# A change to a kernel

A Trainium2 kernel in raw Bass. Each change is traced through the code before it is run; then its result is given, and at the end why.

## The reference

~~~python
import numpy as np
import jax
import jax.numpy as jnp
def _softmax(x, axis=-1):
    return jax.nn.softmax(x, axis=axis)
def _gelu(x):
    return jax.nn.gelu(x, approximate=True)
def _silu(x):
    return jax.nn.silu(x)
def _sigmoid(x):
    return jax.nn.sigmoid(x)
def _layernorm(x, axis=-1, eps=1e-05):
    m = jnp.mean(x, axis=axis, keepdims=True)
    v = jnp.var(x, axis=axis, keepdims=True)
    return (x - m) / jnp.sqrt(v + eps)
def _scatter_add(tgt, idx, src, axis=0):
    return tgt.at[idx].add(src)
def _segment_sum(src, seg, n):
    return jax.ops.segment_sum(src, seg, n)
kernel_name = 'mk_xattn_ffn_d1_seqx_r4_f4103c'
def setup_inputs(seed: int=0):
    np.random.seed(seed)
    _w = jnp.asarray
    def _rec_inputs():
        import jax
        import jax.numpy as jnp
        _rk = jax.random.key(seed)
        x = -7.109e-05 + 0.9999 * jax.random.normal(jax.random.fold_in(_rk, 1), (4, 512, 512), jnp.float32)
        _lenS = 512 - jax.random.randint(jax.random.fold_in(_rk, 7), (4,), 0, max(1, 512 // 4) + 1, jnp.int32)
        _lenS2 = 512 - jax.random.randint(jax.random.fold_in(_rk, 8), (4,), 0, max(1, 512 // 4) + 1, jnp.int32)
        _ctx_512P = jax.random.normal(jax.random.fold_in(_rk, 11), (4, 16, 128), jnp.float32)
        _ctx_512c = jax.random.dirichlet(jax.random.fold_in(_rk, 511), 0.3 * jnp.ones((16,), jnp.float32), (4, 512))
        _ctx_512t = jnp.einsum('bsk,bkd->bsd', _ctx_512c, _ctx_512P)
        _ctx_512t = _ctx_512t * jax.lax.rsqrt(jnp.mean(jnp.square(_ctx_512t)) + 1e-12) * 0.953939
        ctx_512 = 2.81802e-05 + 1.00001 * (_ctx_512t + 0.3 * jax.random.normal(jax.random.fold_in(_rk, 611), (4, 512, 128), jnp.float32))
        return (x, ctx_512)
    x, ctx_512 = _rec_inputs()
    def _L0_xattn_setup():
        import jax, jax.numpy as jnp
        import numpy as np
        EPS = 1e-06
        IMAGE_DIMS = 512
        key = jax.random.key(seed)
        k1, k2, k3 = jax.random.split(key, 3)
        B, I, J, D = (16, 512, 512, 128)
        p = jax.random.normal(k1, (B, I, J), dtype=jnp.float32)
        k_v = jax.random.normal(k2, (B, J, D), dtype=jnp.float32)
        W_k = jax.random.normal(k3, (D, D), dtype=jnp.float32) * (1.0 / np.sqrt(D))
        b_k = jnp.zeros((D,), dtype=jnp.float32)
        ln_gamma = jnp.ones((J,), dtype=jnp.float32)
        ln_beta = jnp.zeros((J,), dtype=jnp.float32)
        return {'p': p, 'k_v': k_v, 'W_k': W_k, 'b_k': b_k, 'ln_gamma': ln_gamma, 'ln_beta': ln_beta}
    _L0_xattn_all = _L0_xattn_setup()
    _L0_xattn_in = {k: v for k, v in _L0_xattn_all.items() if k in ('W_k', 'b_k', 'ln_gamma', 'ln_beta')}
    del _L0_xattn_all
    def _L0_ffn_setup():
        import jax, jax.numpy as jnp
        import numpy as np
        TOP_K = 2
        key = jax.random.key(seed)
        ks = jax.random.split(key, 5)
        B, T, D, E, H = (4, 512, 512, 8, 352)
        s = 1.0 / np.sqrt(D)
        sh = 1.0 / np.sqrt(H)
        return {'x': jax.random.normal(ks[0], (B, T, D), dtype=jnp.float32), 'Wg': jax.random.normal(ks[1], (E, D), dtype=jnp.float32) * s, 'W1': jax.random.normal(ks[2], (E, H, D), dtype=jnp.float32) * s, 'W2': jax.random.normal(ks[3], (E, H, D), dtype=jnp.float32) * s, 'W3': jax.random.normal(ks[4], (E, D, H), dtype=jnp.float32) * sh}
    _L0_ffn_all = _L0_ffn_setup()
    _L0_ffn_in = {k: v for k, v in _L0_ffn_all.items() if k in ('Wg', 'W1', 'W2', 'W3')}
    del _L0_ffn_all
    return {'x': x, 'ctx_512': ctx_512, 'L0_xattn_W_k': _L0_xattn_in['W_k'], 'L0_xattn_b_k': _L0_xattn_in['b_k'], 'L0_xattn_ln_gamma': _L0_xattn_in['ln_gamma'], 'L0_xattn_ln_beta': _L0_xattn_in['ln_beta'], 'L0_ffn_Wg': _L0_ffn_in['Wg'], 'L0_ffn_W1': _L0_ffn_in['W1'], 'L0_ffn_W2': _L0_ffn_in['W2'], 'L0_ffn_W3': _L0_ffn_in['W3']}
def reference(x, ctx_512, L0_xattn_W_k, L0_xattn_b_k, L0_xattn_ln_gamma, L0_xattn_ln_beta, L0_ffn_Wg, L0_ffn_W1, L0_ffn_W2, L0_ffn_W3):
    import jax
    import jax.numpy as jnp
    def _L0_xattn_ref(p, k_v, W_k, b_k, ln_gamma, ln_beta):
        import jax, jax.numpy as jnp
        import numpy as np
        EPS = 1e-06
        IMAGE_DIMS = 512
        kv = k_v @ W_k.T + b_k
        out = jnp.einsum('bij,bjd->bid', p, kv)
        scale = IMAGE_DIMS ** (-0.5)
        sim = jnp.einsum('bid,bjd->bij', out, kv) * scale
        mu = jnp.mean(sim, axis=-1, keepdims=True)
        var = jnp.var(sim, axis=-1, keepdims=True)
        sim = (sim - mu) * jax.lax.rsqrt(var + EPS) * ln_gamma + ln_beta
        attn = jax.nn.softmax(sim, axis=-1)
        return attn
    def _L0_ffn_ref(x, Wg, W1, W2, W3):
        import jax, jax.numpy as jnp
        import numpy as np
        TOP_K = 2
        E = Wg.shape[0]
        scores = jnp.einsum('btd,ed->bte', x, Wg)
        topk_s, topk_i = jax.lax.top_k(scores, TOP_K)
        probs = jax.nn.softmax(topk_s, axis=-1)
        onehot = (topk_i[..., None] == jnp.arange(E)).astype(x.dtype)
        w = jnp.einsum('btk,btke->bte', probs, onehot)
        y = jnp.zeros_like(x)
        for e in range(E):
            h = jax.nn.silu(jnp.einsum('btd,hd->bth', x, W1[e])) * jnp.einsum('btd,hd->bth', x, W2[e])
            y = y + w[..., e:e + 1] * jnp.einsum('bth,dh->btd', h, W3[e])
        return y
    x = x + _L0_xattn_ref(_layernorm(x, axis=-1), ctx_512, L0_xattn_W_k, L0_xattn_b_k, L0_xattn_ln_gamma, L0_xattn_ln_beta)
    x = x + _L0_ffn_ref(_layernorm(x, axis=-1), L0_ffn_Wg, L0_ffn_W1, L0_ffn_W2, L0_ffn_W3)
    return x
_drawn_inputs = setup_inputs
def setup_inputs(seed=0):
    import zlib
    import numpy as np
    out = dict(_drawn_inputs(seed))
    spreads = {'L0_xattn_b_k': (0.0, 2.0),
     'L0_xattn_ln_gamma': (1.0, 0.6),
     'L0_xattn_ln_beta': (0.0, 2.0)}
    factors = {'ctx_512': 2.93, 'L0_xattn_W_k': 5.095}
    for name, (base, spread) in spreads.items():
        noise = np.random.default_rng([zlib.crc32(name.encode()), seed]).standard_normal(out[name].shape)
        drawn = base * np.exp(spread * noise) if base else spread * noise
        out[name] = jnp.asarray(drawn.astype(out[name].dtype))
    for name, factor in factors.items():
        out[name] = (out[name] * factor).astype(out[name].dtype)
    return out
~~~

## The kernel

This version passes the check below. Parts that the changes do not touch are left out, as marked.

~~~python
from contextlib import ExitStack
import numpy as np
import concourse.bass as bass
from concourse import mybir
ALU = mybir.AluOpType
ACT = mybir.ActivationFunctionType
F32, F16, BF16, I32, U32 = mybir.dt.float32, mybir.dt.float16, mybir.dt.bfloat16, mybir.dt.int32, mybir.dt.uint32
AX = mybir.AxisListType
P = 128
B, N, D = 4, 512, 512
C = 128
E, H = 8, 352
T = B * N
TPB = N // P
G = T // P
DC = D // P
HCH = [(0, 128), (128, 128), (256, 96)]
HC = len(HCH)
TOPK = 2
NT = (TOPK * T + E * (P - 1)) // P
NQ = NT + 1
ROW = D + 4
XEPS, SEPS = 1e-5, 1e-6
NTHR = T // P
# ... lines 25 to 42 stand in the diff
def wait(eng, sem, value):
    if isinstance(value, int) and value <= 0:
        return
    eng.wait_ge(sem, value)
def build(nc, x, xT, ctxT, wkT, bk, gamma, beta, wgT, w12, w3, out):
    ctx = ExitStack()
    with ctx:
        def sb(name, shape, dt=F32):
            return ctx.enter_context(nc.sbuf_tensor(name, shape, dt))
        def sem(name):
            return ctx.enter_context(nc.semaphore(name))
        bank = [ctx.enter_context(nc.psum_tensor(f"bank{i}", [P, 512], F32)) for i in range(8)]
        n_table = nc.dram_tensor("n_table", [T, ROW], F32, kind="Internal").ap()
# ... lines 56 to 60 left out
        xT_s = [stage[:, 0:DC * N], Wp[:, 0:2 * DC * N].bitcast(F32)]
# ... lines 62 to 81 left out
        nT_s = sb("nT_s", [P, 2, D])
# ... lines 83 to 85 left out
        ones16 = sb("ones16", [P, P], F16)
        iota = sb("iota", [P, P])
        thr = sb("thr", [P, NTHR])
        tok1 = sb("tok1", [P, G])
# ... lines 90 to 93 left out
        spare_a = sb("spare_a", [P, 2])
        spare_p = sb("spare_p", [1, 16])
# ... lines 96 to 102 stand in the diff
        wrs = sb("wrs", [P, E])
        wrec = sb("wrec", [P, E])
# ... lines 105 to 123 left out
        esum = sb("esum", [P, 2])
        einv = sb("einv", [P, 2])
# ... lines 126 to 134 stand in the diff
        dlt = sb("dlt", [P, G])
        edl = sb("edl", [P, G])
        wden = sb("wden", [P, G])
        wrow = sb("wrow", [P, G, 4])
        oh = sb("oh", [P, G, TOPK, E], F16)
# ... lines 140 to 151 left out
        csum = sb("csum", [P, len(GROUPS), E], F16)
        qstart = sb("qstart", [P, 1])
        sel = sb("sel", [P, NQ], F16)
        tabT = sb("tabT", [P, P], F16)
        posi = sb("posi", [P, G * TOPK], I32)
        qi = sb("qi", [P, G * TOPK], I32)
# ... lines 158 to 164 stand in the diff
        sidx = sb("sidx", [P, NQ], U32)
# ... lines 166 to 175 stand in the diff
        ng = [ng_s[:, k, :] for k in range(3)]
        nTm = [v[:, :].bitcast(F16) for v in (kvg_s, kv_s)]
        act_a = [L_s[:, k, 0:H] for k in range(2)]
        hid = [x1_s[:, k, 0:H] for k in range(2)]
        hT = [n_s[:, k, 0:HC * P].bitcast(F16).rearrange("p (k c m) -> p k (c m)", k=2, m=P) for k in range(2)]
# ... lines 181 to 185 left out
        s_const = sem("s_const")
        s_key = sem("s_key")
# ... lines 188 to 202 left out
        s_wst = sem("s_wst")
        s_zr = sem("s_zr")
        s_ups = sem("s_ups")
        s_ngam = sem("s_ngam")
        s_kvp, s_kv, s_kneg, s_kvc, s_kvjp, s_kvj = [sem(n) for n in ("s_kvp", "s_kv", "s_kneg", "s_kvc", "s_kvjp", "s_kvj")]
        s_Gp, s_G, s_op, s_o, s_ogp, s_prod, s_mp, s_msq, s_kvg = [
            sem(n) for n in ("s_Gp", "s_G", "s_op", "s_o", "s_ogp", "s_prod", "s_mp", "s_msq", "s_kvg")]
        s_dl, s_ed, s_wd, s_w1, s_w2, s_wi = [sem(n) for n in ("s_dl", "s_ed", "s_wd", "s_w1", "s_w2", "s_wi")]
        s_bn, s_mv, s_va, s_al, s_S, s_T, s_L, s_E, s_ei, s_x1 = [
            sem(n) for n in ("s_bn", "s_mv", "s_va", "s_al", "s_S", "s_T", "s_L", "s_E", "s_ei", "s_x1")]
        s_xn, s_sq, s_vr, s_rs, s_n, s_nTp, s_nT, s_scp, s_top, s_ti = [
            sem(n) for n in ("s_xn", "s_sq", "s_vr", "s_rs", "s_n", "s_nTp", "s_nT", "s_scp", "s_top", "s_ti")]
        s_r = sem("s_r")
        s_oh, s_cs, s_rank, s_cntp, s_pick, s_pos, s_rq, s_rqf, s_ohp, s_ohr, s_ohc, s_tab, s_sel, s_tabT, s_gp, s_et, s_eoff, s_esp, s_jcol = [
# ... lines 217 to 223 stand in the diff
        s_sct = sem("s_sct")
        s_yraw = sem("s_yraw")
# ... lines 226 to 235 left out
        def lag(b, i, k):
            while k > i:
                b, i = b - 1, i + TPB
            return b, i - k
        def lead(b, i, k=1):
            return (b, i + k) if i + k < TPB else (b + 1, i + k - TPB)
        def real(b):
            return 0 <= b < B
# ... lines 244 to 249 left out
        def g_of(b, i):
            return b * TPB + i
        def score_bank(g):
            return bank[2 + g % 3] if g > G - TPB else bank[7]
        def ring_free(eng, q):
            eng.wait_ge(s_eoff, 3)
            eng.wait_ge(s_op, B - 1)
            wait(eng, s_tab, min(q - 1, 2))
# ... lines 258 to 261 left out
        def _(eng):
            xrows = x.rearrange("(g p) d -> g p d", p=P)
            orows = out[0:T, :].rearrange("(g p) d -> g p d", p=P)
            nrows = n_table.rearrange("(g p) d -> g p d", p=P)
# ... lines 266 to 272 left out
            for g in range(XAHEAD - 1):
                if g == 2:
                    load_ctx(1)
                    eng.dma_start(xT_s[1], xT[1]).then_inc(s_xT[1], 16)
# ... lines 277 to 280 left out
            def slot(b, i):
                g = g_of(b, i) + XAHEAD
                if g < G:
# ... lines 284 to 291 stand in the diff
                if i == 0 and b + 3 < B and b >= 0:
                    load_ctx(b + 3)
                b1, i1 = lag(b, i, 1)
                if real(b1):
                    g = g_of(b1, i1)
                    eng.wait_ge(s_x1, g + 1)
# ... lines 298 to 312 stand in the diff
            eng.memset(ident[:, :], 0.0).then_inc(s_const, 1)
            eng.memset(below[:, :], 1.0).then_inc(s_const, 1)
            eng.memset(ones[:, :], 1.0).then_inc(s_const, 1)
            eng.memset(half[:, :], -0.5).then_inc(s_const, 1)
            eng.memset(eps_x[:, :], D * XEPS).then_inc(s_const, 1)
# ... lines 318 to 336 left out
            def scale(b, i):
                g, k = g_of(b, i), i % 2
                eng.wait_ge(s_va, g + 1)
                wait(eng, s_T, g - 1)
                eng.tensor_tensor(alpha[:, k:k + 1], va[:, k:k + 1], half[:, :], ALU.pow).then_inc(s_al, 1)
            def norm(b, i):
# ... lines 343 to 347 left out
                eng.tensor_tensor(rstd[:, k:k + 1], vr[:, k:k + 1], half[:, :], ALU.pow).then_inc(s_rs, 1)
                hold(eng, 0, (s_rs, g + 1), (s_stn[g % 4], 16 * (g // 4)), (s_nTp, g - 3))
                eng.tensor_scalar(n_t[g % 4], x_s[g], xneg[:, g % 4:g % 4 + 1], rstd[:, k:k + 1], ALU.add, ALU.mult).then_inc(s_n, 1)
            def weight_scale():
                eng.wait_ge(s_wmax, 1)
                eng.tensor_tensor(wrs[:, :], wsum[:, :], half[:, 0:1].to_broadcast([P, E]), ALU.pow).then_inc(s_wrs, 1)
                eng.wait_ge(s_wrs, 1)
                eng.tensor_scalar(wscale[:, :], wrs[:, :], up_s[:, 0:1], None, ALU.mult).then_inc(s_wsc, 1)
            def weight_inverse():
                eng.tensor_scalar(winvh[:, :], wrs[:, :], up_s[:, 1:2], None, ALU.mult).then_inc(s_winv, 1)
# ... lines 358 to 374 stand in the diff
                wait(eng, s_ngam, 2)
                wait(eng, s_S, TPB * b)
                eng.tensor_tensor(kvg_s[:, :], kv_s[:, :], gam_s[:, :], ALU.mult).then_inc(s_kvg, 1)
# ... lines 378 to 395 stand in the diff
                if n == 13:
                    eng.wait_ge(s_mp, B)
# ... lines 398 to 400 left out
            eng.memset(minus1[:, :], -1.0).then_inc(s_ups, 1)
            eng.wait_ge(s_const, NCONST)
            eng.memset(thr[:, 0:1], -1.0).then_inc(s_ups, 1)
# ... lines 404 to 414 stand in the diff
                    return
                wait(eng, s_mTp, t - 2)
                wait(eng, s_wm, t - 2)
                eng.indirect_dma_start(out=ng[t % 3], out_offset=None, in_=n_table,
                                       in_offset=bass.IndirectOffsetOnAxis(ap=gidx[:, t:t + 1], axis=0)).then_inc(s_ng[t % 3], 16)
# ... lines 420 to 422 left out
            for g in range(G):
# ... lines 424 to 435 left out
        def _(eng):
# ... lines 437 to 456 left out
            def row_squares(b, i):
                g, k = g_of(b, i), i % 2
                eng.wait_ge(s_xn, g + 1)
                eng.wait_ge(s_x1, g + 1)
                wait(eng, s_vr, g - 1)
                wait(eng, s_sq, g)
                eng.activation(junk[:, :], x_s[g], ACT.Square, bias=xneg[:, g % 4:g % 4 + 1],
                               accum_out=ssq[:, k:k + 1]).then_inc(s_sq, 1)
            def scaled(b, i):
                g, k = g_of(b, i), i % 2
                eng.wait_ge(s_S, g + 1)
# ... lines 468 to 482 stand in the diff
                    g, k = g_of(b, i), i % 2
                    eng.wait_ge(s_L, g + 1)
# ... lines 485 to 490 stand in the diff
                bn_, in_ = lead(b, i)
# ... lines 492 to 498 stand in the diff
                if real(bn_) and i == TPB - 1:
                    scaled(bn_, in_)
                if i == 3 and real(b + 2):
                    kv_evac(b + 2)
                if i == 0 and real(b + 1):
                    kvj_evac(b + 1)
                if n == 20:
# ... lines 506 to 511 stand in the diff
                wait(eng, s_w3q, k)
                eng.activation(w3junk, W3[:, e * W3N:(e + 1) * W3N], ACT.Square, accum_out=w3sq[:, e:e + 1]).then_inc(s_w3q, 1)
            def router_exp(b):
                eng.wait_ge(s_dl, b + 1)
                cols = bass.ds(b * TPB, TPB)
                eng.activation(edl[:, cols], dlt[:, cols], ACT.Exp, scale=ROOT_D).then_inc(s_ed, 1)
            def w12_high(k, h):
                if k >= E:
                    return
                eng.wait_ge(s_wsc, 1)
                wait(eng, s_lo, 2 * k - 1)
                eng.activation(Wp[:, 2 * k * W12N + h * WH:2 * k * W12N + (h + 1) * WH], wst[k][:, h * WH:(h + 1) * WH],
                               ACT.Copy, scale=wscale[:, k:k + 1]).then_inc(s_hi, 1)
            def weight_loads(n):
# ... lines 526 to 528 left out
                if n in W3_LOAD_SLOT:
                    e = W3_ORDER[W3_LOAD_SLOT.index(n)]
                    if e < TPB:
                        for g in range(e * W3N // D, (e + 1) * W3N // D):
                            eng.wait_ge(s_xl[g], 32)
                        eng.wait_ge(s_n, (e + 1) * W3N // D)
# ... lines 535 to 537 left out
            kvj_evac(0)
            gram_copy(0)
            o_evac(0)
# ... lines 541 to 546 stand in the diff
                    wait(eng, s_bp, t - 1)
                    eng.activation(nTm[t % 2][:, 0:D], bank[5][:, :], ACT.Copy, scale=NSCALE * ROOT_D).then_inc(s_mT, 1)
            def w3_high(t, e, c):
                if PLAIN <= t < NT:
                    wait(eng, s_yp, t - 1)
                    eng.activation(w3p[t % 2][:, c * D:(c + 1) * D], W3[:, bass.ds(e * W3N + c * D, D)], ACT.Copy,
                                   scale=w3sc[:, bass.ds(e, 1)]).then_inc(s_w3h, 1)
            def tile(t):
# ... lines 555 to 575 left out
                for k in W3_SQUARES[t] if t < len(W3_SQUARES) else ():
                    w3_square(k)
                if t > 0:
# ... lines 579 to 581 left out
                    eng.activation(ym[1 - r], ybank(t - 1)[:, :], ACT.Copy, scale=wm[:, 1 - r:2 - r]).then_inc(s_y, 1)
            eng.wait_ge(s_et, 1)
            eng.wait_ge(s_tab, len(GROUPS))
            eng.wait_ge(s_winv, 2)
# ... lines 586 to 592 stand in the diff
            for t in range(NT + 1):
                tile(t)
        @block.vector
        def _(eng):
            def centre_keys(b):
                eng.wait_ge(s_kv, b + 1)
                eng.tensor_scalar(kneg[:, :], ksum[:, :], -1.0 / N, None, ALU.mult).then_inc(s_kneg, 1)
                eng.wait_ge(s_kneg, b + 1)
                eng.tensor_scalar(kv_s[:, :], kv_s[:, :], kneg[:, 0:1], None, ALU.add).then_inc(s_kvc, 1)
# ... lines 602 to 624 left out
            def classes(q):
                g0, m = GROUPS[q]
                i0 = g0 % TPB
# ... lines 628 to 632 left out
            def class_sums(q):
                g0, m = GROUPS[q]
# ... lines 635 to 637 left out
            def router(b):
                cols = bass.ds(b * TPB, TPB)
# ... lines 640 to 642 left out
            def places(q):
                g0, m = GROUPS[q]
                cols = slice(g0 * TOPK, (g0 + m) * TOPK)
                eng.wait_ge(s_rank, q + 1)
                wait(eng, s_pos, q)
                eng.tensor_tensor(pick[:, 0:m * TOPK, :].rearrange("p (g k) e -> p g k e", k=TOPK), oh[:, g0:g0 + m, :, :],
                                  bank[0][:, 0:m * E].rearrange("p (g e) -> p g e", e=E)[:, :, None, :].to_broadcast([P, m, TOPK, E]),
                                  ALU.mult).then_inc(s_pick, 1)
                eng.wait_ge(s_pick, q + 1)
                with nc.allow_low_precision(reason="whole numbers up to 16384"):
                    eng.tensor_reduce(posi[:, cols], pick[:, 0:m * TOPK, :], AX.X, ALU.add).then_inc(s_pos, 1)
# ... lines 654 to 681 stand in the diff
            def diagonal(k):
                eng.wait_ge(s_wg, k + 1)
                eng.tensor_tensor_reduce(diag[:, :], bank[5][:, P:2 * P], ident[:, :], 1.0, 0.0, ALU.mult, ALU.add,
                                         wsq[:, k:k + 1]).then_inc(s_wq, 1)
            def new_row(b, i):
                g, k = g_of(b, i), i % 2
# ... lines 688 to 690 left out
                eng.scalar_tensor_tensor(x_s[g], L_s[:, k, :], einv[:, k:k + 1], x_s[g], ALU.mult, ALU.add).then_inc(s_x1, 1)
# ... lines 692 to 702 left out
            def w12_low(k, h):
# ... lines 704 to 707 left out
                cols = slice(h * WH, (h + 1) * WH)
# ... lines 709 to 712 left out
            def slot(b, i):
# ... lines 714 to 729 left out
                b1, i1 = lag(b, i, 1)
# ... lines 731 to 739 left out
                b3, i3 = lag(b, i, 4)
                if real(b3):
                    g = g_of(b3, i3)
                    choices(b3, i3)
                    for q, (g0, m) in enumerate(GROUPS):
                        if g == g0 + m - 1:
                            classes(q)
                            if q + 1 < len(GROUPS):
                                class_sums(q)
                    if i3 == 3:
                        router(b3)
                if n == 2 * E:
                    weight_sums()
                if i == 0 and 1 < b < B:
# ... lines 754 to 767 stand in the diff
            eng.wait_ge(s_esp, 1)
            eng.tensor_tensor_reduce(espread[:, :], espread[:, :], emask[:, :], 1.0, 0.0, ALU.mult, ALU.add, jcol[:, :]).then_inc(s_jcol, 1)
            centre_keys(0)
            eng.wait_ge(s_gam, 16 * 2)
            eng.tensor_scalar(gam_s[:, :], gam_s[:, :], -1.0, None, ALU.mult).then_inc(s_ngam, 1)
# ... lines 773 to 802 stand in the diff
                              tend[:, None, :].to_broadcast([P, NQ, E]), ALU.is_ge).then_inc(s_r, 1)
            eng.wait_ge(s_gp, 1)
            eng.tensor_scalar(gidx[:, :], bank[6][:, 0:NQ], -1.0, 0.0, ALU.add, ALU.max).then_inc(s_idx, 1)
            eng.tensor_scalar(tfree[:, 0:NQ], bank[6][:, 0:NQ], 0.0, dump1[:, 0:1], ALU.is_equal, ALU.mult).then_inc(s_r, 1)
            eng.wait_ge(s_r, 6)
            eng.tensor_reduce(ecol[:, :], cmp_t, AX.X, ALU.add).then_inc(s_r, 1)
            eng.wait_ge(s_r, 7)
            eng.scalar_tensor_tensor(sidx[:, :], bank[6][:, 0:NQ], -1.0, tfree[:, 0:NQ], ALU.add, ALU.add).then_inc(s_idx, 1)
# ... lines 811 to 883 left out
        def _(eng):
            tabled = []
            def warm(moving, times, home=5):
                for _ in range(times):
                    eng.matmul(bank[home][:, P:P + moving.shape[-1]], ones16[:, :], moving, start=home != 5 or not tabled, stop=True,
                               skip_group_check=True)
# ... lines 890 to 892 left out
            def rank(q):
                g0, m = GROUPS[q]
# ... lines 895 to 910 left out
                for k in range(TOPK):
                    mm = eng.matmul(bank[0][:, 0:m * E], below[:, :], oh[:, g0:g0 + m, k, :], start=False, stop=(k == TOPK - 1))
                mm.then_inc(s_rank, 1)
            def counts():
                eng.wait_ge(s_wmax, 1)
                eng.wait_ge(s_cs, len(GROUPS) - 1)
                eng.wait_ge(s_oh, len(GROUPS))
                eng.matmul(bank[1][:, 0:E], ones16[:, :], csum[:, len(GROUPS) - 2, :], start=True, stop=False)
                for g in range(G - TPB, G):
                    for k in range(TOPK):
                        mm = eng.matmul(bank[1][:, 0:E], ones16[:, :], oh[:, g, k, :], start=False, stop=(g == G - 1 and k == TOPK - 1))
# ... lines 922 to 942 stand in the diff
                if b > 0:
                    eng.wait_ge(s_ctx[b], 16)
                eng.matmul(bank[0][:, :], wk_s[:, :], ctx_s[:, bass.ds(b * N, N)], start=True, stop=True).then_inc(s_kvp, 1)
            def turn_keys(b):
                eng.wait_ge(s_kvc, b + 1)
                wait(eng, s_msq, b)
                for c in range(TPB):
                    mm = eng.transpose(bank[1][:, c * C:(c + 1) * C], kv_s[:, c * P:(c + 1) * P], ident[:, :])
                mm.then_inc(s_kvjp, 1)
            def gram(b):
# ... lines 953 to 956 left out
                for c in range(TPB):
                    mm = eng.matmul(bank[0][:, 0:C], kvj_s[:, c, :], kvj_s[:, c, :], start=(c == 0), stop=(c == TPB - 1))
                mm.then_inc(s_Gp, 1)
            def outs(b, half_):
# ... lines 961 to 963 left out
                for c in range(2 * half_, 2 * half_ + 2):
                    mm = eng.matmul(bank[1][:, :], kvj_s[:, c, :], xT_s[b % 2][:, c * N:(c + 1) * N], start=(c == 0), stop=(c == DC - 1))
# ... lines 966 to 982 left out
            def turn_n(b, i):
                if real(b):
                    g, k = g_of(b, i), i % 2
                    eng.wait_ge(s_n, g + 1)
                    wait(eng, s_nT, g)
                    for c in range(DC):
                        mm = eng.transpose(bank[6][:, c * P:(c + 1) * P], n_t[g % 4][:, c * P:(c + 1) * P], ident[:, :])
                    mm.then_inc(s_nTp, 1)
# ... lines 991 to 994 left out
            def weight_gram(k, first, last):
                eng.wait_ge(s_w[k], 16)
                wait(eng, s_wq, k)
                for c in range(first, last):
                    w_ = upper[k][:, c * P:(c + 1) * P]
                    mm = eng.matmul(bank[5][:, P:2 * P], w_, w_, start=(c == 0), stop=(c == W12N // P - 1))
                if last == W12N // P:
                    mm.then_inc(s_wg, 1)
            def router(b, i):
                g = g_of(b, i)
                eng.wait_ge(s_nT, g + 1)
                if score_bank(g) is bank[7]:
                    eng.wait_ge(s_ti, g + 1)
                else:
                    eng.wait_ge(s_T, G)
                for c in range(DC):
                    mm = eng.matmul(score_bank(g)[:, 0:E], nT_s[:, i % 2, c * P:(c + 1) * P], wg_s[:, c, :], start=(c == 0), stop=(c == DC - 1))
                mm.then_inc(s_scp, 1)
            def drain(n):
                if n == 17:
# ... lines 1015 to 1034 stand in the diff
                if b >= B:
                    drain(n)
                    return
                b3, i3 = lag(b, i, 4)
                if real(b3):
                    router(b3, i3)
                if n == 2 * E:
                    weight_norms(n)
                if i == 2 and real(b + 1):
# ... lines 1044 to 1055 left out
                if n > GRAM_SLOTS[E - 1][-1]:
                    if n == 2 * E - 1:
                        eng.wait_ge(s_wq, E)
                    warm(ones16[:, :], WARM_SLOT)
                for k, slots in enumerate(GRAM_SLOTS):
                    if n in slots:
                        if k == E - 1 and n == slots[-1]:
                            warm_beside(WARM_SLOT // 2)
                        h, part = slots.index(n), W12N // P // len(slots)
# ... lines 1065 to 1073 stand in the diff
                if i == 2 and real(b + 1):
                    gram_outs(b + 1)
                    sims(ba, ia)
            eng.wait_ge(s_const, NCONST)
            warm(ones16[:, :], WARM_START)
            eng.wait_ge(s_key, 16 * 3)
            keys(0)
            warm(ones16[:, :], 2 * WARM_SLOT)
            turn_keys(0)
            warm(ones16[:, :], WARM_SLOT)
# ... lines 1084 to 1086 left out
            gram_outs(0)
            sims(0, 0)
            eng.wait_ge(s_cin, 16)
            batches(slot)
            eng.wait_ge(s_sel, 1)
            eng.wait_ge(s_tabT, 1)
            eng.matmul(bank[6][:, 0:NQ], tabT[:, :], sel[:, :], start=True, stop=True).then_inc(s_gp, 1)
            warm(oh[:, :, :, :].rearrange("p g k e -> p (g k e)"), WARM_GATHER, 7)
            def turn_rows(t):
                if t < NT:
                    eng.wait_ge(s_ng[t % 3], 16 * (t // 3 + 1))
                    wait(eng, s_ml, t)
                    for c in range(DC):
                        mm = eng.transpose(bank[5][:, c * P:(c + 1) * P], ng[t % 3][:, c * P:(c + 1) * P], ident[:, :])
                    mm.then_inc(s_mTp, 1)
            def up(e, which, r):
                for c in range(DC):
                    n_high, n_low = [nTm[r][:, k * D + c * P:k * D + (c + 1) * P] for k in range(2)]
                    w_high, w_low = [Wp[:, bass.ds(e * (2 * W12N) + (k * W12N + (2 * c + which) * H), H)] for k in range(2)]
                    for k, (n_, w_) in enumerate(((n_high, w_high), (n_high, w_low), (n_low, w_high))):
                        mm = eng.matmul(bank[2 * which + r][:, 0:H], n_, w_, start=(c == 0 and k == 0),
                                        stop=(c == DC - 1 and k == 2))
                return mm
            def down(t, e):
                r = t % 2
                if t < PLAIN:
                    eng.wait_ge(s_hT, t + 1)
                    wait(eng, s_y, t - 1)
                    for c, (h0, n) in enumerate(HCH):
                        mm = eng.matmul(ybank(t)[:, :], hTf[r][0:n, c * P:(c + 1) * P], W3[0:n, bass.ds(e * W3N + c * D, D)], start=(c == 0),
# ... lines 1117 to 1121 left out
                for c, (h0, n) in enumerate(HCH):
                    h_high, h_low = [hT[r][0:n, k, c * P:(c + 1) * P] for k in range(2)]
                    w_high, w_low = [w3p[r][0:n, k * W3N + c * D:k * W3N + (c + 1) * D] for k in range(2)]
                    for k, (h_, w_) in enumerate(((h_high, w_high), (h_low, w_high), (h_high, w_low))):
                        mm = eng.matmul(ybank(t)[:, :], h_, w_, start=(c == 0 and k == 0), stop=(c == HC - 1 and k == 2))
# ... lines 1127 to 1173 left out
    w1, w2, w3 = np.asarray(L0_ffn_W1), np.asarray(L0_ffn_W2), np.asarray(L0_ffn_W3)
# ... lines 1175 to 1194 left out
~~~

## The check

Each version is built for the chip and then run in the instruction-level simulator with its race detector on. The run must end, and the outputs must be finite and agree with the reference within bounds. A version can fail by a data race, a semaphore race, a deadlock, NaN or inf, wrong values, a read of memory that it has not written, or a refusal by the build. The simulator fills memory that was never written with NaN and refuses most reads of bytes that still belong to an earlier tile.

## Change 1, to the kernel above

~~~diff
--- before.py
+++ after.py
@@ -25,18 +25,19 @@
 W12N, W3N = DC * 2 * H, HC * D
 WH = W12N // 2
 EARLY = 2
-PLAIN = E
+PLAIN = E - EARLY
 XAHEAD = 6
 W3_ORDER = (4, 5, 6, 7, 0, 1, 2, 3)
 W3_LOAD_SLOT = (13, 14, 15, 16, 17, 18, 19, 20)
 W12_LOAD_SLOT = (0, 1, 3, 5, 7, 9, 11)
-W3_SQUARES = ((0,), (1,), (2,), (3,), (4,), (5, 6), (7,))
+W3_SQUARES = ((), (), (5,), (6,), (7,))
 GROUPS = ((0, 4), (4, 4), (8, 4), (12, 4))
 WARM_GATHER = 20
 WARM_ROWS = 6
 WARM_SLOT = 12
 GRAM_SLOTS = ((1,), (2,), (3, 4), (5, 6), (7, 8), (9, 10), (11, 12), (13, 14))
 WARM_START = 48
+PAIR = 2
 NSCALE = 2.0 ** 10
 ROOT_D = D ** 0.5
 WSCALE = 2.0 ** 15
@@ -96,7 +97,7 @@
         ones = sb("ones", [P, P])
         guard = sb("guard", [P, E])
         up_s = sb("up_s", [P, 3])
-        minus1 = sb("minus1", [P, TPB])
+        minus1 = sb("minus1", [P, G])
         wsq = sb("wsq", [P, E])
         diag = sb("diag", [P, P])
         wsum = sb("wsum", [P, E])
@@ -126,9 +127,6 @@
         xneg = sb("xneg", [P, 4])
         ssq = sb("ssq", [P, 2])
         vr = sb("vr", [P, 2])
-        iota16 = sb("iota16", [P, P], F16)
-        colr = sb("colr", [P, TPB * TOPK])
-        colq = sb("colq", [P, TPB * TOPK])
         rstd = sb("rstd", [P, 2])
         top = sb("top", [P, TPB, 8])
         topi = sb("topi", [P, TPB, 8], U32)
@@ -158,7 +156,7 @@
         ri = sb("ri", [P, G * TOPK], I32)
         qf = sb("qf", [P, G * TOPK], F16)
         rf = sb("rf", [P, G * TOPK], F16)
-        steps8 = sb("steps8", [P, P, TPB * TOPK], F16)
+        steps2 = sb("steps2", [P, P, PAIR], F16)
         tok16 = sb("tok16", [P, G, TOPK], F16)
         tfree = sb("tfree", [P, 2 * NQ])
         gidx = sb("gidx", [P, NQ], U32)
@@ -166,10 +164,9 @@
         ecol = sb("ecol", [P, NQ])
         ecoli = sb("ecoli", [P, NQ], I32)
         COLS = TPB * TOPK
-        oh_r = xT_s[0][:, 0:P * COLS].bitcast(F16).rearrange("p (a r c) -> p a r c", r=P, c=COLS)
-        oh_c = xT_s[0][:, P * COLS:2 * P * COLS].bitcast(F16).rearrange("p (a r c) -> p a r c", r=P, c=COLS)
-        last_r = xT_s[0][:, P * COLS // 2:P * COLS].bitcast(F16).rearrange("p (c r) -> p c r", r=P)
-        last_q = xT_s[0][:, P * COLS + P * COLS // 2:2 * P * COLS].bitcast(F16).rearrange("p (c r) -> p c r", r=P)
+        PAIRS = COLS // PAIR
+        oh_r = xT_s[0][:, 0:P * COLS].bitcast(F16).rearrange("p (a o r c) -> p a o r c", o=PAIRS, r=P, c=PAIR)
+        oh_c = xT_s[0][:, P * COLS:2 * P * COLS].bitcast(F16).rearrange("p (a o r c) -> p a o r c", o=PAIRS, r=P, c=PAIR)
         cmp_t = beta_s[:, 0:NQ * E].rearrange("p (t e) -> p t e", e=E)
         zrow = prod_s
         w3junk = nT_s[:, :, :].rearrange("p a n -> p (a n)")[:, 0:W3N // 2].bitcast(BF16)
@@ -217,7 +214,6 @@
             sem(n) for n in ("s_oh", "s_cs", "s_rank", "s_cntp", "s_pick", "s_pos", "s_rq", "s_rqf", "s_ohp", "s_ohr", "s_ohc", "s_tab",
                              "s_sel", "s_tabT", "s_gp", "s_et", "s_eoff", "s_esp", "s_jcol")]
         s_idx = sem("s_idx")
-        s_i16, s_col = sem("s_i16"), sem("s_col")
         s_ng = [sem(f"s_ng{i}") for i in range(3)]
         s_mTp, s_mT, s_ml, s_ap, s_a, s_bp, s_h, s_hTp, s_hT, s_hl, s_yp, s_y, s_ws, s_wm = [
             sem(n) for n in ("s_mTp", "s_mT", "s_ml", "s_ap", "s_a", "s_bp", "s_h", "s_hTp", "s_hT", "s_hl", "s_yp", "s_y", "s_ws", "s_wm")]
@@ -284,8 +280,10 @@
                     if g >= G - TPB:
                         eng.wait_ge(s_kvp, g - (G - TPB) + 1)
                     eng.dma_start(x_s[g], xrows[g]).then_inc(s_xl[g], 16)
-                if real(b - 2) and i == (3 if b < B else 1):
-                    router_store(b - 2)
+                if b == 2 and i == 3:
+                    router_store(0, 1, 1)
+                if b == B and i == 0:
+                    router_store(1, 3, 2)
                 if i == 2 and real(b + 2) and b >= 0:
                     eng.wait_ge(s_op, b + 1)
                     eng.dma_start(xT_s[b % 2], xT[bass.ds(b + 2, 1)].rearrange("a p n -> p (a n)")).then_inc(s_xT[b + 2], 16)
@@ -298,15 +296,15 @@
                     eng.dma_start(orows[bass.ds(g, 1)].rearrange("a p d -> (a p) d"), x_s[g]).then_inc(s_xl[g], 16)
                     eng.wait_ge(s_n, g + 1)
                     eng.dma_start(nrows[bass.ds(g, 1), :, 0:D].rearrange("a p d -> (a p) d"), n_t[g % 4]).then_inc(s_stn[g % 4], 16)
-            def router_store(b):
-                eng.wait_ge(s_w2, b + 1)
-                eng.wait_ge(s_wi, len(GROUPS) if b == B - 1 else b + 1)
-                eng.dma_start(nrows[bass.ds(b * TPB, TPB), :, D:ROW].rearrange("g p k -> p g k"),
-                              wrow[:, bass.ds(b * TPB, TPB), :]).then_inc(s_wst, 16)
+            def router_store(first, last, done):
+                eng.wait_ge(s_w2, done)
+                eng.wait_ge(s_wi, last)
+                eng.dma_start(nrows[first * TPB:last * TPB, :, D:ROW].rearrange("g p k -> p g k"),
+                              wrow[:, first * TPB:last * TPB, :]).then_inc(s_wst, 16)
             batches(slot)
             eng.wait_ge(s_zr, 1)
             eng.dma_start(out[T:T + P, :], zrow[:, :]).then_inc(s_zst, 16)
-            router_store(B - 1)
+            router_store(B - 1, B, 3)
             eng.wait_ge(s_sct, 16 * NT)
         @block.gpsimd
         def _(eng):
@@ -358,17 +356,17 @@
                 eng.tensor_tensor(wrec[:, :], wsum[:, :], wrs[:, :], ALU.mult).then_inc(s_wrec, 1)
                 eng.wait_ge(s_wrec, 1)
                 eng.tensor_scalar(winv[:, :], wrec[:, :], up_s[:, 2:3], None, ALU.mult).then_inc(s_winv, 1)
-            def router_weights(b):
-                cols = bass.ds(b * TPB, TPB)
-                eng.wait_ge(s_ed, b + 1)
-                eng.tensor_tensor(wden[:, cols], edl[:, cols], ones[:, 0:TPB], ALU.add).then_inc(s_wd, 1)
-                eng.wait_ge(s_wd, b + 1)
+            def router_weights(first, last, k):
+                cols = slice(first * TPB, last * TPB)
+                eng.wait_ge(s_ed, last)
+                eng.tensor_tensor(wden[:, cols], edl[:, cols], ones[:, cols], ALU.add).then_inc(s_wd, 1)
+                eng.wait_ge(s_wd, k + 1)
                 w1 = wrow[:, cols, 0:1].rearrange("p g a -> p (g a)")
                 w2 = wrow[:, cols, 1:2].rearrange("p g a -> p (g a)")
-                wait(eng, s_w1, b)
-                eng.tensor_tensor(w1, wden[:, cols], minus1[:, 0:TPB], ALU.pow).then_inc(s_w1, 1)
-                eng.wait_ge(s_w1, b + 1)
-                wait(eng, s_w2, b)
+                wait(eng, s_w1, k)
+                eng.tensor_tensor(w1, wden[:, cols], minus1[:, cols], ALU.pow).then_inc(s_w1, 1)
+                eng.wait_ge(s_w1, k + 1)
+                wait(eng, s_w2, k)
                 eng.tensor_tensor(w2, edl[:, cols], w1, ALU.mult).then_inc(s_w2, 1)
             def gamma_keys(b):
                 eng.wait_ge(s_kvc, b + 1)
@@ -378,18 +376,19 @@
             def slot(b, i):
                 bn_, in_ = lead(b, i)
                 b1, i1 = lag(b, i, 1)
-                if real(bn_) and i in (1, 2):
+                if real(bn_) and i == 1:
                     scale(bn_, in_)
+                    scale(bn_, in_ + 1)
                 n = TPB * (b + 1) + i - (TPB - 1)
-                if i == 2 and real(b - 2) and b < B:
-                    router_weights(b - 2)
+                if i == 2 and b == 2:
+                    router_weights(0, 1, 0)
                 if real(b1):
                     norm(b1, i1)
                 if real(bn_) and i in (0, 3):
                     scale(bn_, in_)
                 if n == 2 * E + 1:
                     weight_scale()
-                    router_weights(2)
+                    router_weights(1, 3, 1)
                     weight_inverse()
                 if i == 1 and real(b + 1):
                     gamma_keys(b + 1)
@@ -404,11 +403,11 @@
             gamma_keys(0)
             eng.wait_ge(s_ups, 5)
             batches(slot)
-            router_weights(B - 1)
+            router_weights(B - 1, B, 2)
             eng.wait_ge(s_idx, 1)
             for i in range(4):
                 eng.wait_ge(s_stn[i], 16 * G // 4)
-            eng.wait_ge(s_wst, 16 * B)
+            eng.wait_ge(s_wst, 16 * 3)
             eng.wait_ge(s_zst, 16)
             def gather(t):
                 if t >= NT:
@@ -468,15 +467,17 @@
                 eng.wait_ge(s_al, g + 1)
                 wait(eng, s_x1, g - 1)
                 eng.activation(L_s[:, k, :], bank[2 + g % 3][:, :], ACT.Copy, scale=alpha[:, k:k + 1]).then_inc(s_T, 1)
+            def turned(b, i):
+                if real(b):
+                    g = g_of(b, i)
+                    eng.wait_ge(s_nTp, g + 1)
+                    eng.wait_ge(s_scp, g + 1)
+                    eng.activation(nT_s[:, i % 2, :], bank[6][:, :], ACT.Copy).then_inc(s_nT, 1)
             def slot(b, i):
                 n = TPB * (b + 1) + i - (TPB - 1)
                 weight_loads(n)
-                b3, i3 = lag(b, i, 3)
-                if real(b3):
-                    g = g_of(b3, i3)
-                    eng.wait_ge(s_nTp, g + 1)
-                    eng.wait_ge(s_scp, g + 1)
-                    eng.activation(nT_s[:, i3 % 2, :], bank[6][:, :], ACT.Copy).then_inc(s_nT, 1)
+                if n < 2 * E:
+                    turned(*lag(b, i, 3))
                 if i == 0 and real(b - 2):
                     router_exp(b - 2)
                 if real(b):
@@ -485,6 +486,10 @@
                     wait(eng, s_ei, g - 1)
                     eng.activation(L_s[:, k, :], L_s[:, k, :], ACT.Exp, scale=-1.0, bias=lmin[:, k:k + 1],
                                    accum_out=esum[:, k:k + 1]).then_inc(s_E, 1)
+                if n == 2 * E:
+                    row_squares(*lag(b, i, 1))
+                if n >= 2 * E:
+                    turned(*lag(b, i, 3))
                 if i == 2 and real(b + 1):
                     gram_copy(b + 1)
                     o_evac(b + 1)
@@ -492,7 +497,7 @@
                 if real(bn_) and i < TPB - 1:
                     scaled(bn_, in_)
                 b1, i1 = lag(b, i, 1)
-                if real(b1) and i > 0:
+                if real(b1) and i > 0 and n != 2 * E:
                     row_squares(b1, i1)
                 if real(b) and i == TPB - 1:
                     row_squares(b, i)
@@ -506,6 +511,8 @@
                     w12_high(0, 0)
                     router_exp(B - 1)
                     w12_high(0, 1)
+                    for k in range(3):
+                        w3_square(k)
             def w3_square(k):
                 e = W3_ORDER[k]
                 eng.wait_ge(s_w3[e], 16)
@@ -541,6 +548,9 @@
             batches(slot)
             eng.wait_ge(s_tab, len(GROUPS))
             eng.activation(tabT[:, :], bank[5][:, 0:P], ACT.Copy).then_inc(s_tabT, 1)
+            w3_square(3)
+            w3_square(4)
+            w12_high(1, 0)
             def mT_evac(t):
                 if t < NT:
                     eng.wait_ge(s_mTp, t + 1)
@@ -586,7 +596,6 @@
             for g in range(G - TPB, G):
                 eng.wait_ge(s_xl[g], 32)
             mT_evac(0)
-            w12_high(1, 0)
             w12_high(1, 1)
             eng.activation(spare_a[:, 1:2], half[:, :], ACT.Silu)
             eng.wait_ge(s_ti, G + 1)
@@ -654,28 +663,35 @@
                 eng.wait_ge(s_pos, q + 1)
                 eng.tensor_scalar(ri[:, cols], posi[:, cols], P - 1, None, ALU.bitwise_and).then_inc(s_rq, 1)
                 eng.tensor_scalar(qi[:, cols], posi[:, cols], 7, None, ALU.arith_shift_right).then_inc(s_rq, 1)
-                row, col = (colr[:, :], colq[:, :]) if q == len(GROUPS) - 1 else (rf[:, cols], qf[:, cols])
                 eng.wait_ge(s_rq, 2 * q + 1)
-                eng.tensor_copy(row, ri[:, cols]).then_inc(s_rqf, 1)
+                eng.tensor_copy(rf[:, cols], ri[:, cols]).then_inc(s_rqf, 1)
                 eng.wait_ge(s_rq, 2 * q + 2)
-                eng.tensor_copy(col, qi[:, cols]).then_inc(s_rqf, 1)
+                eng.tensor_copy(qf[:, cols], qi[:, cols]).then_inc(s_rqf, 1)
+            def tile_columns(q):
+                g0, m = GROUPS[q]
+                a, shape = g0 // TPB % 2, [P, PAIRS, P, PAIR]
+                ring_free(eng, q)
+                eng.wait_ge(s_rqf, 2 * q + 2)
+                eng.tensor_tensor(oh_c[:, a, :, :, :], steps2[:, None, :, :].to_broadcast(shape),
+                                  qf[:, g0 * TOPK:(g0 + m) * TOPK].rearrange("p (o c) -> p o c", c=PAIR)[:, :, None, :].to_broadcast(shape),
+                                  ALU.is_equal).then_inc(s_ohp, 1)
+            def tile_tokens(q):
+                g0, m = GROUPS[q]
+                a, shape = g0 // TPB % 2, [P, PAIRS, P, PAIR]
+                eng.wait_ge(s_ohp, q + 1)
+                eng.tensor_tensor(oh_c[:, a, :, :, :], oh_c[:, a, :, :, :], tok16[:, g0:g0 + m, None, :].to_broadcast(shape),
+                                  ALU.mult).then_inc(s_ohc, 1)
+            def row_columns(q, o0, o1):
+                g0, m = GROUPS[q]
+                a, shape = g0 // TPB % 2, [P, o1 - o0, P, PAIR]
+                cols = slice(g0 * TOPK + o0 * PAIR, g0 * TOPK + o1 * PAIR)
+                eng.tensor_tensor(oh_r[:, a, o0:o1, :, :], steps2[:, None, :, :].to_broadcast(shape),
+                                  rf[:, cols].rearrange("p (o c) -> p o c", c=PAIR)[:, :, None, :].to_broadcast(shape),
+                                  ALU.is_equal).then_inc(s_ohr, 1)
             def columns(q):
-                g0, m = GROUPS[q]
-                i0, a = g0 % TPB * TOPK, g0 // TPB % 2
-                ring_free(eng, q)
-                cols, ring = slice(g0 * TOPK, (g0 + m) * TOPK), slice(i0, i0 + m * TOPK)
-                shape = [P, P, m * TOPK]
-                eng.wait_ge(s_rqf, 2 * q + 1)
-                eng.tensor_tensor(oh_r[:, a, :, ring], steps8[:, :, ring], rf[:, None, cols].to_broadcast(shape), ALU.is_equal).then_inc(s_ohp, 1)
-                eng.wait_ge(s_rqf, 2 * q + 2)
-                eng.tensor_tensor(oh_c[:, a, :, ring], steps8[:, :, ring], qf[:, None, cols].to_broadcast(shape), ALU.is_equal).then_inc(s_ohc, 1)
-                eng.wait_ge(s_ohp, q + 1)
-                eng.tensor_tensor(oh_r[:, a, :, ring], oh_r[:, a, :, ring],
-                                  tok16[:, g0:g0 + m, :].rearrange("p g k -> p (g k)")[:, None, :].to_broadcast(shape), ALU.mult).then_inc(s_ohr, 1)
-            def last_column(c):
-                g = G - TPB + c // TOPK
-                eng.tensor_scalar(last_r[:, c, :], iota16[:, :], colr[:, c:c + 1], tok1[:, g:g + 1], ALU.is_equal, ALU.mult).then_inc(s_col, 1)
-                eng.tensor_scalar(last_q[:, c, :], iota16[:, :], colq[:, c:c + 1], None, ALU.is_equal).then_inc(s_col, 1)
+                tile_columns(q)
+                row_columns(q, 0, PAIRS)
+                tile_tokens(q)
             def weight_sums():
                 eng.wait_ge(s_wqp, 1)
                 eng.tensor_tensor(wsum[:, :], bank[1][:, E:2 * E], guard[:, :], ALU.max).then_inc(s_wmax, 1)
@@ -754,14 +770,13 @@
                     places(b - 2)
                 if n == 18:
                     places(2)
-                if n in (11, 16, 18):
-                    columns((11, 16, 18).index(n))
+                if n in (11, 17):
+                    columns((n - 11) // 6)
             eng.memset(spare_v[:, 12:13], 0.0).then_inc(s_scp, 1)
             eng.memset(spare_v[:, 13:14], 0.0).then_inc(s_scp, 1)
             eng.memset(spare_v[:, 15:16], 0.0).then_inc(s_ti, 1)
             eng.wait_ge(s_const, NCONST)
-            eng.tensor_copy(steps8[:, :, :], iota[:, :, None].to_broadcast([P, P, TPB * TOPK])).then_inc(s_eoff, 1)
-            eng.tensor_copy(iota16[:, :], iota[:, :]).then_inc(s_i16, 1)
+            eng.tensor_copy(steps2[:, :, :], iota[:, :, None].to_broadcast([P, P, PAIR])).then_inc(s_eoff, 1)
             eng.tensor_copy(tok16[:, :, :], tok1[:, :, None].to_broadcast([P, G, TOPK])).then_inc(s_eoff, 1)
             eng.tensor_copy(eoff[:, :, :], ecode[:, None, :].to_broadcast([P, TPB, E])).then_inc(s_eoff, 1)
             eng.tensor_tensor(espread[:, :], epart[:, :], ecode[:, :], ALU.subtract).then_inc(s_esp, 1)
@@ -773,30 +788,25 @@
             eng.tensor_scalar(beta_s[:, :], beta_s[:, :], -1.0, None, ALU.mult).then_inc(s_ngam, 1)
             batches(slot)
             last = len(GROUPS) - 1
+            columns(last - 1)
             places(last)
-            eng.wait_ge(s_i16, 1)
-            ring_free(eng, last)
-            eng.wait_ge(s_rqf, 2 * last + 2)
-            last_column(0)
+            tile_columns(last)
             eng.wait_ge(s_ups, 5)
             eng.wait_ge(s_cntp, 1)
             eng.tensor_tensor(cmp_n[:, :, :], bank[1][:, 0:E, None].to_broadcast([P, E, NTHR]),
                               thr[:, None, :].to_broadcast([P, E, NTHR]), ALU.is_gt).then_inc(s_r, 1)
-            last_column(1)
+            tile_tokens(last)
             eng.wait_ge(s_r, 1)
             eng.tensor_reduce(ntile[:, :], cmp_n[:, :, :], AX.X, ALU.add).then_inc(s_r, 1)
-            last_column(2)
+            row_columns(last, 0, PAIRS // 2)
             eng.wait_ge(s_r, 2)
             eng.tensor_tensor_scan(tend[:, :], ntile[:, :], zero8[:, :], 0.0, ALU.add, ALU.add).then_inc(s_r, 1)
-            last_column(3)
+            row_columns(last, PAIRS // 2, PAIRS)
             eng.wait_ge(s_r, 3)
             eng.tensor_tensor(start[:, :], tend[:, :], ntile[:, :], ALU.subtract).then_inc(s_r, 1)
-            last_column(4)
             eng.wait_ge(s_r, 4)
             eng.wait_ge(s_jcol, 1)
             eng.tensor_tensor_reduce(espread[:, :], start[:, :], emask[:, :], 1.0, 0.0, ALU.mult, ALU.add, qstart[:, :]).then_inc(s_r, 1)
-            for c in range(5, TPB * TOPK):
-                last_column(c)
             eng.wait_ge(s_r, 5)
             eng.tensor_scalar(sel[:, :], iota[:, 0:NQ], jcol[:, 0:1], qstart[:, 0:1], ALU.subtract, ALU.is_equal).then_inc(s_sel, 1)
             eng.tensor_tensor(cmp_t, iota[:, 0:NQ, None].to_broadcast([P, NQ, E]),
@@ -922,21 +932,25 @@
                 mm.then_inc(s_cntp, 1)
             def table(q):
                 g0, m = GROUPS[q]
-                i0, a = g0 % TPB * TOPK, g0 // TPB % 2
+                a = g0 // TPB % 2
                 eng.wait_ge(s_ohc, q + 1)
                 eng.wait_ge(s_ohr, q + 1)
                 for c in range(m * TOPK):
-                    mm = eng.matmul(bank[5][:, 0:P], oh_c[:, a, :, i0 + c], oh_r[:, a, :, i0 + c], start=(q == 0 and c == 0),
+                    o, k = c // PAIR, c % PAIR
+                    mm = eng.matmul(bank[5][:, 0:P], oh_c[:, a, o, :, k], oh_r[:, a, o, :, k], start=(q == 0 and c == 0),
                                     stop=False, skip_group_check=True)
                 tabled.append(q)
                 mm.then_inc(s_tab, 1)
             def last_table():
-                for c in range(TPB * TOPK):
-                    eng.wait_ge(s_col, 2 * (c + 1))
-                    mm = eng.matmul(bank[5][:, 0:P], last_q[:, c, :], last_r[:, c, :], start=False, stop=(c == TPB * TOPK - 1),
+                q = len(GROUPS) - 1
+                a = q % 2
+                eng.wait_ge(s_ohc, q + 1)
+                for c in range(COLS):
+                    if c % (COLS // 2) == 0:
+                        eng.wait_ge(s_ohr, q + 1 + 2 * c // COLS)
+                    o, k = c // PAIR, c % PAIR
+                    mm = eng.matmul(bank[5][:, 0:P], oh_c[:, a, o, :, k], oh_r[:, a, o, :, k], start=False, stop=(c == COLS - 1),
                                     skip_group_check=True)
-                    if c < TPB * TOPK - 1:
-                        warm(ones16[:, :], 2)
                 mm.then_inc(s_tab, 1)
             def keys(b):
                 wait(eng, s_prod, b)
@@ -1015,20 +1029,22 @@
                     router(B - 1, 0)
                     warm(ones16[:, :], WARM_SLOT)
                     turn_n(B - 1, 2)
+                if n == 18:
                     router(B - 1, 1)
-                if n == 18:
                     rank(2)
                     warm(ones16[:, :], WARM_SLOT // 2)
                     turn_n(B - 1, 3)
+                if n == 19:
                     router(B - 1, 2)
                     warm(ones16[:, :], WARM_SLOT // 2)
-                if n == 19:
+                if n == 20:
                     router(B - 1, 3)
-                if n == 20:
                     table(1)
                     rank(3)
                     counts()
+                    warm(ones16[:, :], WARM_SLOT)
                     table(2)
+                    warm(ones16[:, :], WARM_SLOT)
                     last_table()
             def slot(b, i):
                 n = TPB * (b + 1) + i - (TPB - 1)
@@ -1065,9 +1081,10 @@
                         weight_gram(k, h * part, (h + 1) * part)
                         if k == E - 1 and n != slots[-1]:
                             warm_beside(WARM_SLOT // 2)
-                turn_n(*lag(b, i, 2))
                 if n == 15:
                     table(0)
+                    warm(ones16[:, :], WARM_SLOT)
+                turn_n(*lag(b, i, 2))
                 if i == 1 and real(b + 1):
                     gram(b + 1)
                     outs(b + 1, 0)
~~~

### Trace

1. Hunks in order.
 - Constants: `PLAIN` 8→6, five `W3_SQUARES` entries, `PAIR = 2`.
 - `minus1` widens to [P,16]. `iota16`, `colr`, `colq`, `s_i16`, `s_col`, `last_r`, `last_q` go.
 - `steps8`→`steps2` [P,128,2]. `oh_r`/`oh_c` get the layout (a o r c).
 - Sync: `router_store` makes three stores instead of four.
 - GpSimd: `router_weights` over ranges; two `scale` calls at i==1; `s_wst` awaited to 48.
 - ScalarE: `turned`, an earlier `row_squares` at n==16, five early `w3_square`, an earlier `w12_high(1, 0)`.
 - VectorE: `tile_columns`, `tile_tokens`, `row_columns`; `columns` at n 11, 17 and after the batches.
 - TensorE: `table`, `last_table`, drain slots and warm matmuls (bank 5) rearranged.

2. Ring layout. `xT_s[0][:, 0:P * COLS]` is 1024 fp32, or 2048 fp16, which is a=2 × o=4 × r=128 × c=2. `oh_c` takes the next 1024 fp32, so the extent is unchanged. `qf` columns are ordered (g,k); "(o c)" makes o the group offset and c the choice. `o, k = c // PAIR, c % PAIR` reads the same order, and `tok16[:, g0:g0 + m, None, :]` is [P,4,1,2]. Tokens move from `oh_r` to `oh_c`, which leaves each matmul product the same; values to 128 and token numbers up to about 2048 are whole numbers that fp16 holds.

3. Is a broadcast with three free dimensions legal on VectorE? The unchanged `pick` multiply already needs three uncollapsible ones (g, k with step 0, e). The new patterns (2,0,1) and (0,2,1) have the same rank, so the count closes.

4. Initialisation and ring reuse. `steps2` is one of three `s_eoff` increments with `tok16` and `eoff`; `ring_free` waits for 3. `tile_columns` also waits `s_rqf` 2q+2, which covers both `rf` and `qf`, so `row_columns` after it is covered. Reuse: q=2 needs `s_tab` 1, q=3 needs 2; tables 0 and 1 used those halves. The in-place multiply waits `s_ohp` q+1.

5. Counts for the tables. `s_ohr` gets 1, 2, 3 from `columns` 0..2, then 4 and 5 from the two halves. `last_table` waits 3+1+0=4 at c=0 and 4+1=5 at c=4; c=0..3 read o=0,1, the first half. `s_ohc` reaches 4. `s_tab` reaches 4, which ScalarE awaits.

6. Can the tail deadlock? TensorE n=20: `router(B - 1, 3)`, `table(1)`, `rank(3)`, `counts()`, `table(2)`, `last_table()`. VectorE after its batches: `columns(2)` needs `s_tab` 1 (n=15); `places(3)` needs `s_rank` 4, issued before `table(2)`; `tile_columns(3)` needs `s_tab` 2; the compare needs `s_cntp`, issued before `table(2)`. No cycle.

7. Warm matmuls. After `table(0)`, `tabled` is non-empty, so `start` is False and no `first_mm` clears bank 5. By the Trainium skill's PSUM page a start would clear the bits of the whole bank; the only start in the table is q=0, c=0. `warm` writes columns P:2P, whose last reader `diagonal` is awaited through `s_wq` E at n=15. The table's columns 0:P are untouched.

8. Drain of the turned rows, g = n−1. `s_scp` begins at 2. At n=18 `turned` for g=14 wants 15, met by router 12 at n=17; `turn_n` 15 wants `s_nT` 15, given by that copy. At n=19 `turned` 15 wants `s_scp` 16, met by router 13 at n=18. Router 14 at n=19 wants `s_nT` 15, and router 15 at n=20 wants 16. VectorE's `choices` 12..15 fall at n=17..20. The moves close.
 At n=16 `row_squares` 14 runs early, then 15 under i==3; the third call is excluded, so `s_sq` keeps its order.

9. Does early `w3_square(0)` overwrite `nT_s` while router 15 reads it? `w3junk` covers 768 of 1024 fp32, so it reaches slot 1. The call follows `router_exp(B - 1)`, which waits `s_dl` 4. That comes from VectorE's `router(3)` after `choices` 15, which consumes router 15's scores. The bodies are partly left out, but the scores cannot be used without that matmul. The ScalarE queue is strict FIFO, and the semaphore wait precedes the squares. Indices 0..4, then 5, 6, 7 in tiles 2, 3, 4 each wait `s_w3q` k; none is skipped or repeated. Loads of e=4,5,6 are issued at n=13..15, e=7 and 0 at 16 and 17, before use.

10. GpSimd `scale` at i==1, g=4b+3. It wants `s_va` 4b+4 and `s_T` 4b+2. The second comes from ScalarE's `scaled` in slot (b,0). The earlier call in the same slot has already raised `s_al` to 4b+3, so ScalarE's `scaled` 4b+2 can proceed. Only `norm` of (b,0) is held back; its row is first needed by `turn_n` in slot (b,2). `sims` and the statistics lines are left out in part; the printed `gram_outs(b + 1)` then `sims(ba, ia)` at i==2 implies a lead of two, so `sims` 4b+3 lies in slot (b,1), before that. `alpha` slot 1 was released by `s_T` 4b+2.

11. Router weights. Calls (0,1,0), (1,3,1), (3,4,2) want `s_ed` 1, 3, 4; ScalarE gives 1 at n=9, 3 at n=17, 4 at n=20. `s_wd`, `s_w1`, `s_w2` reach k+1. Columns reach 16, inside `ones` [P,128] and the widened `minus1`, written under `s_ups`. The stores want `s_w2` 1, 2, 3 and `s_wi` 1, 3, 4; the total is 48, and only the full total is awaited, as the Trainium skill's DMA page asks.

12. `w12_high(1, 0)` now precedes the waits on `s_et`, `s_winv` and `s_xl[12..15]`. It writes `Wp` columns 5632..7039; `xT_s[1]` ends at 4096. Its own waits are `s_wsc` and `s_lo` 1. What `x_s[12..15]` and `wst` alias is left out, as is the place of VectorE's `w12_low(0, 0)`. If that stood behind an operation needing `mT_evac(0)` there would be a cycle; no printed line says so. The call follows `tabT`, so everything VectorE needs for `gidx` is already issued.

13. `PLAIN` 6. Squares now end at tile 4 against 6 before, and the first scaled tile is 6 against 8, so the two-tile margin stays. `w3_high` and `down` both test `PLAIN`; the scale's computation and the aliases of `w3p` are left out.

14. Weighing. No printed line yields a fault. The riskiest new access is the early squares' write into `nT_s`, closed by `eng.wait_ge(s_dl, b + 1)` in `router_exp`. What remains is the left-out layout behind steps 12 and 13. The forecast is a pass.

Verdict before the run: it passes the check (chance of passing: 77 in 100).

### Result

The version passed the check. It also gave the right result on a Trainium2 chip.

## Why change 1 passed

A near version gave wrong values:

~~~text
output 0 (4, 512, 512): relative error 2.817e-01 (under 2e-2 is asked for); farthest at (2, 263, 481): -0.579785168170929 for -2.9720559120178223
~~~

From that version to this one (the hunks that bear on the fault; 7 others are left out):

~~~diff
--- before.py
+++ after.py
@@ -38,5 +38,5 @@
 GRAM_SLOTS = ((1,), (2,), (3, 4), (5, 6), (7, 8), (9, 10), (11, 12), (13, 14))
 WARM_START = 48
-QW = 64
+PAIR = 2
 NSCALE = 2.0 ** 10
 ROOT_D = D ** 0.5
@@ -165,6 +165,7 @@
         ecoli = sb("ecoli", [P, NQ], I32)
         COLS = TPB * TOPK
-        oh_r = xT_s[0][:, 0:P * COLS].bitcast(F16).rearrange("p (a r c) -> p a r c", r=P, c=COLS)
-        oh_c = xT_s[0][:, P * COLS:P * COLS + QW * COLS].bitcast(F16).rearrange("p (a r c) -> p a r c", r=QW, c=COLS)
+        PAIRS = COLS // PAIR
+        oh_r = xT_s[0][:, 0:P * COLS].bitcast(F16).rearrange("p (a o r c) -> p a o r c", o=PAIRS, r=P, c=PAIR)
+        oh_c = xT_s[0][:, P * COLS:2 * P * COLS].bitcast(F16).rearrange("p (a o r c) -> p a o r c", o=PAIRS, r=P, c=PAIR)
         cmp_t = beta_s[:, 0:NQ * E].rearrange("p (t e) -> p t e", e=E)
         zrow = prod_s
@@ -545,5 +548,8 @@
             batches(slot)
             eng.wait_ge(s_tab, len(GROUPS))
-            eng.activation(tabT[0:QW, :], bank[5][0:QW, 0:P], ACT.Copy).then_inc(s_tabT, 1)
+            eng.activation(tabT[:, :], bank[5][:, 0:P], ACT.Copy).then_inc(s_tabT, 1)
+            w3_square(3)
+            w3_square(4)
+            w12_high(1, 0)
             def mT_evac(t):
                 if t < NT:
@@ -665,22 +670,26 @@
             def tile_columns(q):
                 g0, m = GROUPS[q]
-                a, cols, shape = g0 // TPB % 2, slice(g0 * TOPK, (g0 + m) * TOPK), [P, QW, COLS]
+                a, shape = g0 // TPB % 2, [P, PAIRS, P, PAIR]
                 ring_free(eng, q)
                 eng.wait_ge(s_rqf, 2 * q + 2)
-                eng.tensor_tensor(oh_c[:, a, :, :], steps8[:, 0:QW, :], qf[:, None, cols].to_broadcast(shape), ALU.is_equal).then_inc(s_ohp, 1)
+                eng.tensor_tensor(oh_c[:, a, :, :, :], steps2[:, None, :, :].to_broadcast(shape),
+                                  qf[:, g0 * TOPK:(g0 + m) * TOPK].rearrange("p (o c) -> p o c", c=PAIR)[:, :, None, :].to_broadcast(shape),
+                                  ALU.is_equal).then_inc(s_ohp, 1)
             def tile_tokens(q):
                 g0, m = GROUPS[q]
-                a, shape = g0 // TPB % 2, [P, QW, COLS]
+                a, shape = g0 // TPB % 2, [P, PAIRS, P, PAIR]
                 eng.wait_ge(s_ohp, q + 1)
-                eng.tensor_tensor(oh_c[:, a, :, :], oh_c[:, a, :, :],
-                                  tok16[:, g0:g0 + m, :].rearrange("p g k -> p (g k)")[:, None, :].to_broadcast(shape), ALU.mult).then_inc(s_ohc, 1)
-            def row_columns(q, c0, c1):
+                eng.tensor_tensor(oh_c[:, a, :, :, :], oh_c[:, a, :, :, :], tok16[:, g0:g0 + m, None, :].to_broadcast(shape),
+                                  ALU.mult).then_inc(s_ohc, 1)
+            def row_columns(q, o0, o1):
                 g0, m = GROUPS[q]
-                a, cols = g0 // TPB % 2, slice(g0 * TOPK + c0, g0 * TOPK + c1)
-                eng.tensor_tensor(oh_r[:, a, :, c0:c1], steps8[:, :, c0:c1], rf[:, None, cols].to_broadcast([P, P, c1 - c0]),
+                a, shape = g0 // TPB % 2, [P, o1 - o0, P, PAIR]
+                cols = slice(g0 * TOPK + o0 * PAIR, g0 * TOPK + o1 * PAIR)
+                eng.tensor_tensor(oh_r[:, a, o0:o1, :, :], steps2[:, None, :, :].to_broadcast(shape),
+                                  rf[:, cols].rearrange("p (o c) -> p o c", c=PAIR)[:, :, None, :].to_broadcast(shape),
                                   ALU.is_equal).then_inc(s_ohr, 1)
             def columns(q):
                 tile_columns(q)
-                row_columns(q, 0, COLS)
+                row_columns(q, 0, PAIRS)
                 tile_tokens(q)
             def weight_sums():
@@ -928,5 +937,6 @@
                 eng.wait_ge(s_ohr, q + 1)
                 for c in range(m * TOPK):
-                    mm = eng.matmul(bank[5][0:QW, 0:P], oh_c[:, a, :, c], oh_r[:, a, :, c], start=(q == 0 and c == 0),
+                    o, k = c // PAIR, c % PAIR
+                    mm = eng.matmul(bank[5][:, 0:P], oh_c[:, a, o, :, k], oh_r[:, a, o, :, k], start=(q == 0 and c == 0),
                                     stop=False, skip_group_check=True)
                 tabled.append(q)
@@ -939,5 +949,6 @@
                     if c % (COLS // 2) == 0:
                         eng.wait_ge(s_ohr, q + 1 + 2 * c // COLS)
-                    mm = eng.matmul(bank[5][0:QW, 0:P], oh_c[:, a, :, c], oh_r[:, a, :, c], start=False, stop=(c == COLS - 1),
+                    o, k = c // PAIR, c % PAIR
+                    mm = eng.matmul(bank[5][:, 0:P], oh_c[:, a, o, :, k], oh_r[:, a, o, :, k], start=False, stop=(c == COLS - 1),
                                     skip_group_check=True)
                 mm.then_inc(s_tab, 1)
@@ -1097,5 +1108,5 @@
             eng.wait_ge(s_sel, 1)
             eng.wait_ge(s_tabT, 1)
-            eng.matmul(bank[6][:, 0:NQ], tabT[0:QW, :], sel[0:QW, :], start=True, stop=True).then_inc(s_gp, 1)
+            eng.matmul(bank[6][:, 0:NQ], tabT[:, :], sel[:, :], start=True, stop=True).then_inc(s_gp, 1)
             warm(oh[:, :, :, :].rearrange("p g k e -> p (g k e)"), WARM_GATHER, 7)
             def turn_rows(t):
~~~

The place most easily broken is the width of the tile-number one-hot. `posi` is summed under the reason "whole numbers up to 16384", and `arith_shift_right` by 7 makes it `qi`. Since 16384 / 128 = 128, `qf` can run to 127, although NT is 39 and NQ is 40. These numbers therefore come before compaction; NTHR = 16 tiles for each of 8 experts also makes 128. `sel`, built from `jcol` and `qstart`, compacts them afterwards.

The passing version keeps all 128 columns: `oh_c` has `r=P`, the matmul writes `bank[5][:, 0:P]`, and `tabT[:, :]` meets `sel[:, :]`.

The near version has `QW = 64`. `steps8[:, 0:QW, :]` compares only with 0 to 63, so a pair at tile number 64 or above matches nothing and its token never enters the table. Its `bank[6]` entry is then 0: `gidx` becomes 0 by the `max`, and `tfree` sends the result to the dump row. The token lacks that expert's share, which fits finite values with relative error 2.817e-01.

If experts stand 16 tiles apart, experts 4 to 7 are lost; this is likely, since the lines that set `ecode` are left out and the message names only values. The rule comes from the code. The kernel before the change also kept full width, by `r=P` and `steps8[:, :, ring]`.

The trace in hindsight. The forecast was right, but its support is partial. Step 2 set down "r=128" and "values to 128" without asking whether tile numbers exceed NQ = 40, the point on which the near version broke; step 14 ranked the `nT_s` write as riskiest instead.

Step 8's "turned rows, g = n−1" is false: the slot's row is n−1, the turned row n−4 (14 at n=18), as its own numbers use. Step 10's "first needed by `turn_n` in slot (b,2)" is false: the sync slot (b,1) already waits `s_n` for that row's store. Its "Only `norm` of (b,0) is held back" is false too: `gamma_keys(b + 1)` stands behind the second `scale` in the same slot, though it waits for `s_S` 4b+4 by itself.

Steps 9, 10, 12 and 13 rested partly on left-out lines. The pass settles for this version that these, and step 12's possible cycle, do not fail the check; the chip result was also right.

To carry over. When a one-hot table is re-laid or narrowed, take its width from the largest index compared, here the position before compaction shifted by 7, and not from the smaller count of tiles used after `sel`.
